# Folding the output projection phase into the attention block, with the head tiles placed in a retired query operand buffer

A Trainium2 kernel in raw Bass, reviewed for correctness before it was run.

## The reference

~~~python
import numpy as np
import jax
import jax.numpy as jnp
def _softmax(x, axis=-1):
    return jax.nn.softmax(x, axis=axis)
def _gelu(x):
    return jax.nn.gelu(x, approximate=True)
def _silu(x):
    return jax.nn.silu(x)
def _sigmoid(x):
    return jax.nn.sigmoid(x)
def _layernorm(x, axis=-1, eps=1e-05):
    m = jnp.mean(x, axis=axis, keepdims=True)
    v = jnp.var(x, axis=axis, keepdims=True)
    return (x - m) / jnp.sqrt(v + eps)
def _scatter_add(tgt, idx, src, axis=0):
    return tgt.at[idx].add(src)
def _segment_sum(src, seg, n):
    return jax.ops.segment_sum(src, seg, n)
kernel_name = 'mk_prb_d1_jaxref_r4_0ad9c4'
def setup_inputs(seed: int=0):
    np.random.seed(seed)
    _w = jnp.asarray
    def _L0_attn_setup():
        import jax, jax.numpy as jnp
        import numpy as np
        NUM_HEADS = 16
        PHI = 1.6180339887
        STRIDE = 4
        LOCAL = 8
        def _strided_allowed(S):
            i = jnp.arange(S)[:, None]
            j = jnp.arange(S)[None, :]
            return (j % STRIDE == 0) | (jnp.abs(i - j) <= LOCAL)
        key = jax.random.key(seed)
        ks = jax.random.split(key, 6)
        B, S, H = (2, 512, 256)
        scale = H ** (-0.5)
        x = jax.random.normal(ks[0], (B, S, H), jnp.float32)
        q_w = jax.random.normal(ks[1], (H, H), jnp.float32) * scale
        k_w = jax.random.normal(ks[2], (H, H), jnp.float32) * scale
        v_w = jax.random.normal(ks[3], (H, H), jnp.float32) * scale
        o_w = jax.random.normal(ks[4], (H, H), jnp.float32) * scale
        o_b = jax.random.normal(ks[5], (H,), jnp.float32) * 0.01
        unity_scale = jnp.asarray(PHI, jnp.float32)
        return {'x': x, 'q_w': q_w, 'k_w': k_w, 'v_w': v_w, 'o_w': o_w, 'o_b': o_b, 'unity_scale': unity_scale}
    _L0_attn_in = _L0_attn_setup()
    def _L0_ffn_setup():
        import jax, jax.numpy as jnp
        import numpy as np
        FP8_MAX = 448.0
        key = jax.random.key(seed)
        k_x, k_w, k_b = jax.random.split(key, 3)
        B, S, IN, OUT = (4, 2048, 256, 256)
        x = jax.random.normal(k_x, (B, S, IN), dtype=jnp.float32)
        w_fp32 = jax.random.normal(k_w, (OUT, IN), dtype=jnp.float32)
        weight_fp8 = w_fp32.astype(jnp.float8_e4m3fn).astype(jnp.float32)
        bias = jax.random.normal(k_b, (OUT,), dtype=jnp.float32)
        input_scale = jnp.ones((1,), dtype=jnp.float32)
        weight_scale = jnp.ones((1,), dtype=jnp.float32)
        return {'x': x, 'weight_fp8': weight_fp8, 'bias': bias, 'input_scale': input_scale, 'weight_scale': weight_scale}
    _L0_ffn_in = _L0_ffn_setup()
    _d = {'L0_attn_x': _L0_attn_in['x'], 'L0_attn_q_w': _L0_attn_in['q_w'], 'L0_attn_k_w': _L0_attn_in['k_w'], 'L0_attn_v_w': _L0_attn_in['v_w'], 'L0_attn_o_w': _L0_attn_in['o_w'], 'L0_attn_o_b': _L0_attn_in['o_b'], 'L0_attn_unity_scale': _L0_attn_in['unity_scale'], 'L0_ffn_weight_fp8': _L0_ffn_in['weight_fp8'], 'L0_ffn_bias': _L0_ffn_in['bias'], 'L0_ffn_input_scale': _L0_ffn_in['input_scale'], 'L0_ffn_weight_scale': _L0_ffn_in['weight_scale']}
    _x0 = _d['L0_attn_x']
    _d['L0_attn_x'] = jax.random.normal(jax.random.fold_in(jax.random.key(seed), 1), (4, 2048, 256), dtype=_x0.dtype)
    del _x0
    return _d
def reference(L0_attn_x, L0_attn_q_w, L0_attn_k_w, L0_attn_v_w, L0_attn_o_w, L0_attn_o_b, L0_attn_unity_scale, L0_ffn_weight_fp8, L0_ffn_bias, L0_ffn_input_scale, L0_ffn_weight_scale):
    def _L0_attn_ref(x, q_w, k_w, v_w, o_w, o_b, unity_scale):
        import jax, jax.numpy as jnp
        import numpy as np
        NUM_HEADS = 16
        PHI = 1.6180339887
        STRIDE = 4
        LOCAL = 8
        def _strided_allowed(S):
            i = jnp.arange(S)[:, None]
            j = jnp.arange(S)[None, :]
            return (j % STRIDE == 0) | (jnp.abs(i - j) <= LOCAL)
        B, S, H = x.shape
        NH = NUM_HEADS
        D = H // NH
        q = (x @ q_w).reshape(B, S, NH, D).transpose(0, 2, 1, 3)
        k = (x @ k_w).reshape(B, S, NH, D).transpose(0, 2, 1, 3)
        v = (x @ v_w).reshape(B, S, NH, D).transpose(0, 2, 1, 3)
        q = q * jax.nn.sigmoid(unity_scale)
        scores = jnp.einsum('bhqd,bhkd->bhqk', q, k) / jnp.sqrt(jnp.asarray(D, x.dtype))
        allowed = _strided_allowed(S)
        scores = jnp.where(allowed, scores, -jnp.inf)
        attn = jax.nn.softmax(scores, axis=-1)
        out = jnp.einsum('bhqk,bhkd->bhqd', attn, v)
        out = out.transpose(0, 2, 1, 3).reshape(B, S, H)
        return out @ o_w + o_b
    def _L0_ffn_ref(x, weight_fp8, bias, input_scale, weight_scale):
        import jax, jax.numpy as jnp
        import numpy as np
        FP8_MAX = 448.0
        x_q = jnp.clip(x / input_scale, -FP8_MAX, FP8_MAX)
        x_dq = x_q.astype(jnp.float8_e4m3fn).astype(x.dtype) * input_scale
        w_dq = weight_fp8 * weight_scale
        out = jnp.einsum('bsi,oi->bso', x_dq, w_dq) + bias
        return out
    x = L0_attn_x
    xn = _layernorm(x, axis=-1)
    x = x + _L0_attn_ref(xn, L0_attn_q_w, L0_attn_k_w, L0_attn_v_w, L0_attn_o_w, L0_attn_o_b, L0_attn_unity_scale) + _L0_ffn_ref(xn, L0_ffn_weight_fp8, L0_ffn_bias, L0_ffn_input_scale, L0_ffn_weight_scale)
    return x
_drawn_inputs = setup_inputs
def setup_inputs(seed=0):
    import zlib
    import numpy as np
    out = dict(_drawn_inputs(seed))
    spreads = {}
    factors = {'L0_attn_q_w': 8.0,
     'L0_attn_k_w': 8.0,
     'L0_attn_v_w': 8.0,
     'L0_attn_o_w': 8.0,
     'L0_attn_o_b': 200.0,
     'L0_ffn_bias': 3.561}
    for name, (base, spread) in spreads.items():
        noise = np.random.default_rng([zlib.crc32(name.encode()), seed]).standard_normal(out[name].shape)
        drawn = base * np.exp(spread * noise) if base else spread * noise
        out[name] = jnp.asarray(drawn.astype(out[name].dtype))
    for name, factor in factors.items():
        out[name] = (out[name] * factor).astype(out[name].dtype)
    return out
~~~

## The kernel before

This version passed the check below.

Parts that the change does not touch are left out, as marked.

~~~python
from contextlib import ExitStack
import concourse.bass as bass
from concourse import mybir
F32 = mybir.dt.float32
BF16 = mybir.dt.bfloat16
I32 = mybir.dt.int32
ALU = mybir.AluOpType
ACT = mybir.ActivationFunctionType
AX_X = mybir.AxisListType.X
B, S, H = 4, 2048, 256
NH, D = 16, 16
P = 128
KC = H // P
CH = 512
TT = CH // P
CPB = S // CH
G, HG = 4, 4
NIT = B * G
STEPS = NIT * CPB
STRIDE, LOCAL = 4, 8
NS = S // STRIDE
WIN = (P + 2 * LOCAL) // STRIDE * (STRIDE - 1)
WSTEP = P // STRIDE * (STRIDE - 1)
WPAD = LOCAL // STRIDE * (STRIDE - 1)
PARTS = 3
KR = 6 * D
KM = KR + PARTS
QK_LOADS = 2 * 6
VW = 2 * D
EPS = 1e-5
FP8_MAX = 448.0
FP8_MIN_NORMAL = 2.0 ** -6
ROUND = 1.5 * 2.0 ** 20
BIG = 1e30
MASKS = 3
def chunks(eng, body):
    for n in range(-1, 3):
        body(0, n)
# ... lines 39 to 41 left out
    for n in range(B * CPB - CPB - 1, B * CPB):
        body(0, n)
def load_qk(eng, dram, operands, it, par, which=("k_op", "q_op"), rows=range(6)):
    q, k = dram["qk"]
    for op, source, parts in (("k_op", k, (0, 1, 2, 0, 1, 0)), ("q_op", q, (0, 0, 0, 1, 1, 2))):
# ... lines 47 to 51 left out
def part_project(nc, io, dram, keep):
    with ExitStack() as ctx:
        def sb(name, shape, dt=F32):
            return ctx.enter_context(nc.sbuf_tensor(name, shape, dt))
        def sem(name):
            return ctx.enter_context(nc.semaphore(name))
        ps = ctx.enter_context(nc.psum_tensor("ps_project", [P, 8, CH], F32))
# ... lines 59 to 129 left out
        def _(sp):
            sp.dma_start(x_in[:, 0], x_rows[0]).then_inc(x_loaded[0], 16)
            sp.dma_start(scales[:, 0:1], io["input_scale"].partition_broadcast(P)).then_inc(scales_loaded, 16)
            sp.dma_start(scales[:, 1:2], io["weight_scale"].partition_broadcast(P)).then_inc(scales_loaded, 16)
            sp.dma_start(bias[:], io["ffn_bias"].partition_broadcast(P)).then_inc(scales_loaded, 16)
            sp.dma_start(bias_o[:], io["o_b"].partition_broadcast(P)).then_inc(scales_loaded, 16)
            sp.dma_start(keep["ident"][:], io["ident"]).then_inc(ident_loaded, 16)
            sp.dma_start(x_in[:, 1], x_rows[1]).then_inc(x_loaded[1], 16)
            for w, name in ((wq, "q_w"), (wk, "k_w"), (wv, "v_w")):
                sp.dma_start(w[:], io[name].rearrange("(k p) f -> p k f", p=P)).then_inc(w_loaded, 16)
            sp.dma_start(w8[:], io["w8T"].rearrange("(k p) f -> p k f", p=P)).then_inc(w8_loaded, 16)
            sp.dma_start(keep["unity"][:], io["unity"].partition_broadcast(P)).then_inc(rest_loaded, 16)
            sp.dma_start(max_mask_f, io["max_mask"].rearrange("m p n -> p m n")).then_inc(rest_loaded, 16)
            sp.dma_start(key_mask_f[0:WIN], io["key_mask"].rearrange("m p n -> p m n")).then_inc(rest_loaded, 16)
            sp.dma_start(keep["wo"][:], io["o_w"].rearrange("(k p) f -> p k f", p=P)).then_inc(rest_loaded, 16)
            sp.wait_ge(zeros_set, 1)
            for edge in (0, LOCAL + S):
                for half_edge in range(2):
                    rows = slice(edge + half_edge * LOCAL // 2, edge + (half_edge + 1) * LOCAL // 2)
                    sp.dma_start(dram["v"][:, rows, :].rearrange("i t w -> i (t w)"), zeros).then_inc(pads_stored, 16)
            def body(j, n):
                c = CPB * j + n
# ... lines 152 to 184 left out
        def _(pool):
            nc.gpsimd.memset(zeros, 0.0).then_inc(zeros_set, 1)
            nc.gpsimd.memset(v_sb[:, 0, :, :, D:VW], 1.0).then_inc(v_set, 1)
            nc.gpsimd.memset(v_sb[:, 1, :, :, D:VW], 1.0).then_inc(v_set, 1)
            pool.wait_ge(bias_ready, 2)
            def body(j, n):
                c = CPB * j + n
                k, k1 = n % 2, (n + 1) % 2
                if not (isinstance(c, int) and c + 1 > B * CPB - 1):
                    pool.wait_ge(x_loaded[k1], 16 * (half(j, n + 1) + 1))
                    nc.gpsimd.tensor_tensor(base[:, c + 1].rearrange("p (t f) -> p t f", t=TT), x_in[:, k1],
                                            bias[:].unsqueeze(1).broadcast_to([P, TT, H]),
                                            ALU.add).then_inc(xb_ready, 1)
                if isinstance(c, int) and c < 0:
                    return
                pool.wait_ge(power_ready, c + 1)
                nc.gpsimd.tensor_tensor(quant[:], quant[:], power[:], ALU.add).then_inc(sum_ready, 1)
                pool.wait_ge(sum_ready, c + 1)
                if not (isinstance(c, int) and c < 2):
                    pool.wait_ge(f_ready, c - 1)
                nc.gpsimd.tensor_tensor(y8[:, k], quant[:], power[:], ALU.subtract).then_inc(y8_ready, 1)
                if isinstance(c, int) and c == 0:
                    pool.wait_ge(rest_loaded, 16 * 4)
                    nc.gpsimd.tensor_copy(keep["max_mask"][:], max_mask_f).then_inc(masks_ready, 1)
                    nc.gpsimd.tensor_copy(keep["key_mask"][0:WIN], key_mask_f[0:WIN]).then_inc(masks_ready, 1)
                    nc.gpsimd.tensor_copy(keep["ident_bf"][:], keep["ident"][:]).then_inc(masks_ready, 1)
                    pool.wait_ge(masks_ready, 3)
                    pool.wait_ge(pads_stored, 16 * 4)
# ... lines 213 to 256 left out
        def _(dve):
# ... lines 258 to 269 left out
            def add_linear(c):
                dve.wait_ge(f_ready, c + 1)
                dve.wait_ge(xb_ready, c + 1)
                nc.vector.tensor_tensor(base[:, c], ps_f.rearrange("p a f -> p (a f)"), base[:, c],
                                        ALU.add).then_inc(base_ready, 1)
            def layernorm(j, n):
                c, k = CPB * j + n, n % 2
# ... lines 277 to 280 left out
                for t in range(TT):
                    last = nc.vector.bn_stats(stats[:, t], x_in[:, k, t])
                last.then_inc(stat, 1)
                dve.wait_ge(stat, done + 1)
                nc.vector.tensor_copy(counts[:], stats[:, :, 0])
                for t in range(TT):
                    last = nc.vector.bn_aggr(mv[:, t], stats[:, t])
                last.then_inc(stat, 1)
                dve.wait_ge(stat, done + 2)
                nc.vector.tensor_scalar(var[:], mv[:, :, 1], EPS, None, ALU.add).then_inc(var_ready, 1)
                dve.wait_ge(dev_ready, c + 1)
                nc.vector.reciprocal(newton[:, 0], dev[:]).then_inc(stat, 1)
# ... lines 293 to 296 left out
                dve.wait_ge(stat, done + 5)
                nc.vector.tensor_scalar(newton[:, 1], newton[:, 2], -0.5, 1.5, ALU.mult, ALU.add).then_inc(stat, 1)
                dve.wait_ge(stat, done + 6)
                nc.vector.tensor_tensor(rstd[:], newton[:, 1], newton[:, 0], ALU.mult).then_inc(stat, 1)
# ... lines 301 to 303 left out
                for t in range(TT):
                    last = nc.vector.tensor_scalar(xn[:, k, t], x_in[:, k, t], mv[:, t, 0:1],
                                                   rstd[:, t:t + 1], ALU.subtract, ALU.mult)
                last.then_inc(xn_ready, 1)
            def cut(c, k, w):
                src = (ps_q, ps_k)[w]
# ... lines 310 to 342 left out
            nc.vector.reciprocal(scales[:, 2:3], scales[:, 0:1]).then_inc(bias_ready, 1)
            nc.vector.tensor_tensor(bias[:], bias[:], bias_o[:], ALU.add).then_inc(bias_ready, 1)
            dve.wait_ge(bias_ready, 2)
            chunks(dve, body)
            add_linear(B * CPB - 1)
        @block.tensor
        def _(pe):
            pe.wait_ge(ident_loaded, 16)
            def body(j, n):
# ... lines 352 to 355 left out
                if main:
# ... lines 357 to 361 left out
                    for m in range(KC):
                        for i in range(KC):
                            last = nc.tensor.matmul(ps_q[:, m], wq[:, i, m * P:(m + 1) * P], xnT[:, k, i],
                                                    start=(i == 0), stop=(i == KC - 1))
                    last.then_inc(q_ready, 1)
                if ahead:
                    pe.wait_ge(xn_ready, c + 2)
                    if not (isinstance(c, int) and c < 1):
                        pe.wait_ge(base_ready, c)
                    for i in range(KC):
                        for t in range(TT):
                            last = nc.tensor.transpose(ps_t[:, i, t * P:(t + 1) * P],
                                                       xn[:, k1, t, i * P:(i + 1) * P], keep["ident"][:])
                    last.then_inc(t_ready, 1)
                if main:
                    if not (isinstance(c, int) and c < 1):
# ... lines 378 to 380 left out
                    for m in range(KC):
                        for cols, keys in ((slice(0, ns), grouped[:, :, :, 0]), (slice(ns, CH), grouped[:, :, :, 1:])):
                            for i in range(KC):
                                last = nc.tensor.matmul(ps_k[:, m, cols], wk[:, i, m * P:(m + 1) * P], keys[:, i],
                                                        start=(i == 0), stop=(i == KC - 1))
                    last.then_inc(k_ready, 1)
                    if not (isinstance(c, int) and c < 1):
                        pe.wait_ge(v_copied, c)
                    for t in range(TT):
                        for i in range(KC):
                            last = nc.tensor.matmul(ps_v[:, t // 2, t % 2 * H:(t % 2 + 1) * H],
                                                    xnT[:, k, i, t * P:(t + 1) * P], wv[:, i],
                                                    start=(i == 0), stop=(i == KC - 1))
                    last.then_inc(v_ready, 1)
                    if isinstance(c, int) and c == 0:
                        pe.wait_ge(w8_ready, 1)
# ... lines 397 to 401 left out
                    for t in range(TT):
                        for i in range(KC):
                            for part in range(PARTS):
                                last = nc.tensor.matmul(ps_f[:, t // 2, t % 2 * H:(t % 2 + 1) * H],
                                                        y8[:, k, i, t * P:(t + 1) * P], w8_parts[:, part, i],
                                                        start=(i == 0 and part == 0),
                                                        stop=(i == KC - 1 and part == PARTS - 1))
                    last.then_inc(f_ready, 1)
            chunks(pe, body)
ROUNDS = NS // P + 1
SU = ROUNDS * HG
S_BANKS = 4
M_AT = 1
FIRST, LAST = -2, STEPS + 1
def v_units(s):
    units = []
    for r in range(ROUNDS):
        if r == M_AT and -1 <= s and s + 1 < STEPS:
            units.append(("negmax",))
        if s + 2 < STEPS:
            units += [("max", r * HG + h) for h in range(HG)]
    return units
def part_attend(nc, dram, keep):
    before = {FIRST: 0}
    for s in range(FIRST, LAST + 1):
        before[s + 1] = before[s] + len(v_units(s))
    class Step:
        def __init__(self, j, n):
            self.j, self.n = j, n
        def at(self, d=0):
            return 2 * CPB * self.j + self.n + d
        def exists(self, d=0):
            return not isinstance(self.at(d), int) or 0 <= self.at(d) < STEPS
        def queries(self, d=0):
            return (self.n + d) % CPB
        def iteration(self, d=0):
            return 2 * self.j + (self.n + d) // CPB
        def parity(self, d=0):
            return (self.n + d) // CPB % 2
        def half_iteration(self, d=0):
            return self.j + (self.n + d) // CPB // 2
        def half(self, d=0):
            return CPB * self.j + (self.n + d) // 2
        def units(self):
            return v_units(self.n)
        def unit(self, d, i):
            return 2 * CPB * len(v_units(2)) * self.j + before[self.n + d] + i + 1
        def unit_named(self, d, kind):
            return self.unit(d, v_units(self.n + d).index(kind))
        def bank_free(self, i):
# ... lines 452 to 456 left out
            return self.unit(-1, max(u for u in range(count) if u % 3 == i))
    def steps(eng, body):
        for n in range(FIRST, 2):
            body(Step(0, n))
# ... lines 461 to 465 left out
    with ExitStack() as ctx:
        def sb(name, shape, dt=F32):
            return ctx.enter_context(nc.sbuf_tensor(name, shape, dt))
        def sem(name):
            return ctx.enter_context(nc.semaphore(name))
        ps = ctx.enter_context(nc.psum_tensor("ps_attend", [P, 8, CH], F32))
# ... lines 472 to 487 left out
        scale = sb("scale", [P, 2])
        tails_set = sem("tails_set")
        ones_set = sem("ones_set")
        scale_ready = sem("scale_ready")
        qk_loaded = keep["qk_loaded"]
        v_loaded = [sem(f"v_loaded{i}") for i in range(2)]
        s_ready = sem("s_ready")
        exp_done = sem("exp_done")
        pv_done = sem("pv_done")
        out_copied = sem("out_copied")
        u_ready = sem("u_ready")
        u_used = sem("u_used")
        top_chain = sem("top_chain")
        negmax_ready = sem("negmax_ready")
        negmax_stored = sem("negmax_stored")
        negmax_loaded = sem("negmax_loaded")
        sums_stored = sem("sums_stored")
        sums_loaded = sem("sums_loaded")
        shares_ready = sem("shares_ready")
        shares_stored = sem("shares_stored")
        shares_loaded = sem("shares_loaded")
        attn_ready = sem("attn_ready")
        attn_stored = [sem(f"attn_stored{i}") for i in range(2)]
        block = ctx.enter_context(nc.Block())
        def window(tile):
            return NS - WPAD + WSTEP * tile
        @block.gpsimd
        def _(pool):
            for par in range(2):
                nc.gpsimd.memset(k_op[par][:, HG * S:], 0.0).then_inc(tails_set, 1)
                pool.wait_ge(tails_set, par + 1)
            for par in range(2):
                nc.gpsimd.memset(k_op[par][KR:KM, 0:HG * S], 1.0).then_inc(ones_set, 1)
                pool.wait_ge(ones_set, par + 1)
            def body(st):
                if st.n >= 2:
                    par = st.n % 2
                    pool.wait_ge(shares_loaded, 16 * st.at(-1))
                    nc.gpsimd.tensor_tensor(out_rows[:, par], out_rows[:, par], share_rows[:],
                                            ALU.mult).then_inc(attn_ready, 1)
            steps(pool, body)
        @block.sync
        def _(sp):
            def load_v(it, par, windows=range(-1, STRIDE - 1)):
                v = dram["v"][it]
                for r in windows:
                    if r < 0:
                        to, src = v_op[par][:, 0:NS // P, :], v[LOCAL:LOCAL + S, :].rearrange(
                            "(c p r) w -> r p c w", p=P, r=STRIDE)[0]
                    else:
                        to = v_op[par][r:WIN:STRIDE - 1, NS // P:, :]
                        src = bass.AP(tensor=v.tensor, offset=v.offset + (1 + r) * HG * VW,
                                      ap=[[STRIDE * HG * VW, WIN // 3], [P * HG * VW, S // P], [1, HG * VW]])
                    sp.dma_start(to, src).then_inc(v_loaded[par], 16)
            load_v(0, 0)
            def load_piece(st, piece):
                place, it, par = st.queries(), st.iteration(CPB), st.parity(CPB)
                if not (st.exists() and st.exists(CPB - place)):
                    return
                if place < 2:
                    if st.n >= CPB and place == piece == 0:
                        sp.wait_ge(s_ready, SU * st.at())
                    load_qk(sp, dram, {"q_op": q_op[par], "k_op": k_op[par], "qk_loaded": qk_loaded}, it, par,
                            ("k_op", "q_op")[place:place + 1], range(3 * piece, 3 * piece + 3))
                else:
                    if st.n >= CPB and place == 2 and piece == 0:
                        sp.wait_ge(pv_done, ROUNDS * st.at(-2))
                    r = 2 * (place - 2) + piece - 1
                    load_v(it, par, range(r, r + 1))
            def body(st):
                if st.n >= 2:
                    sp.wait_ge(shares_ready, st.at(-1))
                    sp.dma_start(dram["shares"].rearrange("h (p w) -> (h p) w", w=HG * CH // P), shares[:]
                                 ).then_inc(shares_stored, 16)
                    sp.wait_ge(shares_stored, 16 * st.at(-1))
                    sp.dma_start(share_rows[:], dram["shares"].unsqueeze(1).broadcast_to([HG, VW, CH])
                                 ).then_inc(shares_loaded, 16)
                load_piece(st, 0)
                if st.n >= 2:
                    sp.wait_ge(attn_ready, st.at(-1))
                    cols = slice(st.queries(-2) * CH, (st.queries(-2) + 1) * CH)
                    sp.dma_start(dram["attn"][st.iteration(-2), :, cols], out_rows[:, st.n % 2]
                                 ).then_inc(attn_stored[st.n % 2], 16)
                if st.n >= 1 and st.exists(-1):
                    sp.wait_ge(out_copied, st.at())
                    sp.dma_start(dram["sums"], out_rows[D::VW, (st.n - 1) % 2]).then_inc(sums_stored, 16)
                load_piece(st, 1)
                if st.n >= 1 and st.exists(-1):
                    sp.wait_ge(sums_stored, 16 * st.at())
                    sp.dma_start(sums[:], dram["sums"].rearrange("h (p w) -> (h p) w", w=HG * CH // P)
                                 ).then_inc(sums_loaded, 16)
            steps(sp, body)
            for k in range(2):
                sp.wait_ge(attn_stored[k], 16 * STEPS // 2)
        @block.scalar
        def _(act):
            nc.scalar.activation(scale[:, 0:1], keep["unity"][:], ACT.Tanh, scale=0.5).then_inc(scale_ready, 1)
            act.wait_ge(scale_ready, 2)
            def copy_out(st):
                act.wait_ge(pv_done, ROUNDS * st.at())
                if st.n >= 3:
                    act.wait_ge(attn_stored[(st.n - 1) % 2], 16 * st.half(-1))
                nc.scalar.activation(out_rows[:, (st.n - 1) % 2], ps_o, ACT.Copy).then_inc(out_copied, 1)
            def body(st):
                for r in range(ROUNDS):
                    for h in range(HG):
                        if st.exists():
                            i = r * HG + h
                            act.wait_ge(s_ready, SU * st.at() + i + 1)
                            if h == 0 and st.n >= 1:
                                act.wait_ge(pv_done, ROUNDS * st.at(-1) + r + 1)
                            rows = P if r < ROUNDS - 1 else WIN
                            nc.scalar.activation(probs[0:rows, r, h], ps_s[i % S_BANKS][0:rows], ACT.Exp,
                                                 scale=scale[0:rows, 1:2]).then_inc(exp_done, 1)
                        if r == 2 and h == 0 and st.exists(-1):
                            copy_out(st)
                        if ("negmax",) in st.units() and r == 2 and h == 0:
                            par = st.n % 2
                            act.wait_ge(u_used, st.unit_named(0, ("negmax",)))
                            if st.n >= 1:
                                act.wait_ge(negmax_loaded, 16 * st.at(0))
                            act.dma_start(dram["negmax"][par].rearrange("k (t q) -> (k t) q", q=P),
                                          negmax_rows[0:HG * PARTS * TT, par]).then_inc(negmax_stored, 16)
                        if ("negmax",) in st.units() and r == 3 and h == 2:
                            cols = slice(st.queries(1) * CH, (st.queries(1) + 1) * CH)
                            act.wait_ge(negmax_stored, 16 * st.at(2))
                            act.dma_start(
                                q_op[st.parity(1)][KR:KM, :].rearrange("p (h s) -> p h s", h=HG)[:, :, cols],
                                dram["negmax"][st.n % 2].rearrange("(h a) s -> a h s", a=PARTS)
                                ).then_inc(negmax_loaded, 16)
            steps(act, body)
        @block.vector
        def _(dve):
            dve.wait_ge(scale_ready, 1)
            nc.vector.tensor_scalar(scale[:, 1:2], scale[:, 0:1], 0.5 * D ** -0.5, 0.5 * D ** -0.5, ALU.mult,
                                    ALU.add).then_inc(scale_ready, 1)
            def body(st):
                units = st.units()
                def turn_sums():
                    dve.wait_ge(sums_loaded, 16 * st.at(-1))
                    if st.n >= 3:
                        dve.wait_ge(shares_stored, 16 * st.at(-2))
                    nc.vector.reciprocal(shares[:], sums[:]).then_inc(shares_ready, 1)
                if st.n >= 2 and not units:
                    turn_sums()
                for i, unit in enumerate(units):
                    if st.n >= 2 and i == min(HG, len(units)) - 1:
# ... lines 635 to 637 left out
                    if unit[0] == "max":
# ... lines 639 to 642 left out
                        else:
                            ins = nc.vector.tensor_reduce(
                                peak[:, 1, h], src[:, 0:TT * WIN].rearrange("p (t w) -> p t w", t=TT), AX_X, ALU.max)
                    else:
                        par = st.n % 2
                        if st.n >= 1:
# ... lines 649 to 651 left out
                    ins.then_inc(u_used, 1)
                if st.exists(2):
                    dve.wait_ge(u_used, st.unit(0, len(units) - 1))
                    done = 4 * st.at(2)
                    parts = negmax[:, st.n % 2]
                    nc.vector.tensor_tensor(top[:], peak[:, 0], peak[:, 1], ALU.max).then_inc(top_chain, 1)
                    dve.wait_ge(top_chain, done + 1)
                    nc.vector.tensor_scalar(parts[:, :, 0], top[:], -1.0, None, ALU.mult).then_inc(top_chain, 1)
                    dve.wait_ge(top_chain, done + 2)
                    nc.vector.scalar_tensor_tensor(top_rest[:], top[:], -1.0, parts[:, :, 0], ALU.mult,
                                                   ALU.subtract).then_inc(top_chain, 1)
                    dve.wait_ge(top_chain, done + 3)
                    nc.vector.tensor_copy(parts[:, :, 1], top_rest[:]).then_inc(top_chain, 1)
                    dve.wait_ge(top_chain, done + 4)
                    nc.vector.tensor_tensor(parts[:, :, 2], top_rest[:], parts[:, :, 1],
                                            ALU.subtract).then_inc(negmax_ready, 1)
            steps(dve, body)
        @block.tensor
        def _(pe):
            def score(st, r, h):
                i = r * HG + h
                q, k, q0 = q_op[st.parity()], k_op[st.parity()], h * S + st.queries() * CH
                if i == 0:
                    pe.wait_ge(negmax_loaded, 16 * st.at(1))
                    if st.n == 0:
                        pe.wait_ge(ones_set, 2)
                if i >= S_BANKS or st.n >= 1:
                    pe.wait_ge(exp_done, SU * st.at() + i - S_BANKS + 1)
                if r < ROUNDS - 1:
                    ins = nc.tensor.matmul(ps_s[i % S_BANKS], k[0:KM, h * S + r * P:h * S + (r + 1) * P],
                                           q[0:KM, q0:q0 + CH], start=True, stop=True)
                else:
                    mask = {0: 0, CPB - 1: 2}.get(st.queries(), 1)
                    nc.tensor.matmul(ps_s[i % S_BANKS][0:WIN], keep["ident_bf"][0:WIN, 0:WIN], keep["key_mask"][0:WIN, mask],
                                     start=True, stop=False)
                    for t in range(TT):
                        at = h * S + window(st.queries() * TT + t)
                        ins = nc.tensor.matmul(ps_s[i % S_BANKS][0:WIN, t * P:(t + 1) * P], k[0:KM, at:at + WIN],
                                               q[0:KM, q0 + t * P:q0 + (t + 1) * P], start=False, stop=(t == TT - 1))
                ins.then_inc(s_ready, 1)
            def unit(st, i, kind, m):
                bank = ps_v[i % 3]
# ... lines 694 to 719 left out
            def weigh(st, d, r):
# ... lines 721 to 726 left out
                if r < ROUNDS - 1:
                    pe.wait_ge(exp_done, SU * st.at(d) + (r + 1) * HG)
                    for h in range(HG):
                        ins = nc.tensor.matmul(out[h * VW:(h + 1) * VW], v[:, r, h * VW:(h + 1) * VW], probs[:, r, h],
                                               start=(r == 0), stop=False)
                else:
                    pe.wait_ge(exp_done, SU * st.at(d + 1))
                    for t in range(TT):
                        tile = NS // P + st.queries(d) * TT + t
                        for h in range(HG):
                            ins = nc.tensor.matmul(out[h * VW:(h + 1) * VW, t * P:(t + 1) * P],
                                                   v[0:WIN, tile, h * VW:(h + 1) * VW],
                                                   probs[0:WIN, r, h, t * P:(t + 1) * P],
                                                   start=False, stop=(t == TT - 1))
                ins.then_inc(pv_done, 1)
            def body(st):
                units = list(enumerate(st.units()))
                def next_unit():
                    i, u = units.pop(0)
                    unit(st, i, u[0], u[-1])
                for r in range(ROUNDS):
                    if r == M_AT and units and units[0][1] == ("negmax",):
                        next_unit()
                    for h in range(HG):
                        if st.exists():
                            score(st, r, h)
                        if units and units[0][1][0] == "max":
                            next_unit()
                    if r >= 2 and st.exists():
                        weigh(st, 0, r - 2)
                    if r < 2 and st.exists(-1):
                        weigh(st, -1, r + 3)
            pe.wait_ge(tails_set, 2)
            steps(pe, body)
def part_finish(nc, io, dram, keep, out):
    with ExitStack() as ctx:
        def sb(name, shape, dt=F32):
            return ctx.enter_context(nc.sbuf_tensor(name, shape, dt))
        def sem(name):
            return ctx.enter_context(nc.semaphore(name))
        ps = ctx.enter_context(nc.psum_tensor("ps_finish", [P, 8, CH], F32))
        ps_y = [ps[:, 2 * i:2 * i + 2] for i in range(4)]
        heads = sb("heads", [P, CPB, KC, CH])
        heads_loaded = [sem(f"heads_loaded{i}") for i in range(CPB)]
        y_ready = sem("y_ready")
        total_ready = sem("total_ready")
        out_stored = sem("out_stored")
        base = keep["base"].rearrange("p (c t) f -> p c (t f)", t=TT)
        out_rows = out.rearrange("b (c t p) f -> (b c) p t f", t=TT, p=P)
        block = ctx.enter_context(nc.Block())
        @block.sync
        def _(sp):
            def load(j, n):
                for i in range(KC):
                    rows = dram["attn"][bass.ds(j * G + 2 * i, 2), :, n * CH:(n + 1) * CH].rearrange(
                        "g (h r) s -> (g h) r s", r=VW)
                    sp.dma_start(heads[:, n, i], rows[:, 0:D]).then_inc(heads_loaded[n], 16)
            for n in range(CPB):
                load(0, n)
            with sp.Fori(1, B) as j:
                for n in range(CPB):
                    sp.wait_ge(y_ready, CPB * j + n - CPB + 1)
                    load(j, n)
        @block.tensor
        def _(pe):
            def body(j, n):
                c = CPB * j + n
                pe.wait_ge(heads_loaded[n], 16 * KC * (j + 1))
                if not isinstance(j, int):
                    pe.wait_ge(total_ready, c - CPB + 1)
                for t in range(TT):
                    for i in range(KC):
                        last = nc.tensor.matmul(ps_y[n][:, t // 2, t % 2 * H:(t % 2 + 1) * H],
                                                heads[:, n, i, t * P:(t + 1) * P], keep["wo"][:, i],
                                                start=(i == 0), stop=(i == KC - 1))
                last.then_inc(y_ready, 1)
            for n in range(CPB):
                body(0, n)
            with pe.Fori(1, B) as j:
                for n in range(CPB):
                    body(j, n)
        @block.vector
        def _(dve):
            with dve.Fori(0, B) as j:
                for n in range(CPB):
                    c = CPB * j + n
                    dve.wait_ge(y_ready, c + 1)
                    nc.vector.tensor_tensor(base[:, c], ps_y[n].rearrange("p a f -> p (a f)"), base[:, c],
                                            ALU.add).then_inc(total_ready, 1)
        @block.scalar
        def _(act):
            with act.Fori(0, B) as j:
                for n in range(CPB):
                    c = CPB * j + n
                    act.wait_ge(total_ready, c + 1)
                    act.dma_start(out_rows[c], keep["base"].rearrange("p (c t) f -> p c t f", t=TT)[:, c]
                                  ).then_inc(out_stored, 16)
            act.wait_ge(out_stored, 16 * B * CPB)
def build(nc, io, out):
    dram = {
        "qk": [nc.dram_tensor(f"{n}_parts_dram", [PARTS, NIT, HG * D, S], BF16).ap() for n in "qk"],
        "v": nc.dram_tensor("v_dram", [NIT, LOCAL + S + LOCAL, HG * VW], F32).ap(),
        "attn": nc.dram_tensor("attn_dram", [NIT, HG * VW, S], F32).ap(),
        "sums": nc.dram_tensor("sums_dram", [HG, CH], F32).ap(),
        "shares": nc.dram_tensor("shares_dram", [HG, CH], F32).ap(),
        "negmax": nc.dram_tensor("negmax_dram", [2, HG * PARTS, CH], BF16).ap(),
    }
    with ExitStack() as ctx:
        def sb(name, shape, dt=F32):
            return ctx.enter_context(nc.sbuf_tensor(name, shape, dt))
        keep = {
            "ident": sb("ident", [P, P]),
            "ident_bf": sb("ident_bf", [P, P], BF16),
            "max_mask": sb("max_mask", [P, MASKS, TT * WIN], BF16),
            "key_mask": sb("key_mask", [P, MASKS, CH], BF16),
            "base": sb("base", [P, B * S // P, H]),
            "q_op": sb("q_op0", [P, HG * S], BF16),
            "k_op": sb("k_op0", [P, HG * S + 2 * WPAD], BF16),
            "qk_loaded": [ctx.enter_context(nc.semaphore(f"qk_loaded{i}")) for i in range(2)],
            "wo": sb("wo", [P, KC, H]),
            "unity": sb("unity", [P, 1]),
        }
        part_project(nc, io, dram, keep)
        part_attend(nc, dram, keep)
        part_finish(nc, io, dram, keep, out)
def kernel(L0_attn_x, L0_attn_q_w, L0_attn_k_w, L0_attn_v_w, L0_attn_o_w, L0_attn_o_b, L0_attn_unity_scale,
           L0_ffn_weight_fp8, L0_ffn_bias, L0_ffn_input_scale, L0_ffn_weight_scale):
    import numpy as np
    import concourse.bacc as bacc
    from concourse.bass_utils import run_bass_kernel_spmd
    q = np.arange(P)
    key = np.arange(WIN)
    rel = STRIDE * (key // 3) + 1 + key % 3 - LOCAL
    near = np.abs(rel[:, None] - q[None, :]) <= LOCAL
    seen = np.stack([np.stack([near] * TT, 1)] * MASKS)
    seen[0, :, 0] &= (rel >= 0)[:, None]
    seen[MASKS - 1, :, TT - 1] &= (rel < P)[:, None]
    key_mask = np.where(seen, np.float32(0), np.float32(-BIG)).reshape(MASKS, WIN, CH)
    max_mask = np.where(seen.transpose(0, 3, 2, 1), np.float32(0), np.float32(-BIG)).reshape(MASKS, P, TT * WIN)
    def columns(w):
        w = np.asarray(w).reshape(H, KC, G // KC, HG, D)
        return np.ascontiguousarray(w.transpose(0, 1, 2, 4, 3)).reshape(H, H)
    arrays = {
        "x": np.asarray(L0_attn_x),
# ... lines 871 to 885 left out
    io = {n: nc.dram_tensor(f"in_{n}", a.shape, mybir.dt.from_np(a.dtype), kind="ExternalInput").ap()
          for n, a in arrays.items()}
    out = nc.dram_tensor("out", [B, S, H], F32, kind="ExternalOutput").ap()
# ... lines 889 to 892 left out
~~~

## The change

The separate finishing block is removed, and its head loads, output-projection matmuls, additions into `base` and stores run at the end of the attention block. Batch 0's head rows are prefetched by the sync engine during the last attention iteration, when `q_op[0]` is no longer needed, and the head tiles live in an F32 view of that buffer. The scalar queue loads the later batches and the sync queue stores the results. The projection alternates between two PSUM bank pairs; no barrier between blocks and no extra SBUF is needed.

~~~diff
--- before.py
+++ after.py
@@ -420,9 +420,9 @@
             units.append(("negmax",))
         if s + 2 < STEPS:
             units += [("max", r * HG + h) for h in range(HG)]
     return units
-def part_attend(nc, dram, keep):
+def part_attend(nc, dram, keep, out):
     before = {FIRST: 0}
     for s in range(FIRST, LAST + 1):
         before[s + 1] = before[s] + len(v_units(s))
     class Step:
@@ -507,8 +507,20 @@
         shares_stored = sem("shares_stored")
         shares_loaded = sem("shares_loaded")
         attn_ready = sem("attn_ready")
         attn_stored = [sem(f"attn_stored{i}") for i in range(2)]
+        heads_loaded = [sem(f"heads_loaded{i}") for i in range(CPB)]
+        y_ready = sem("y_ready")
+        total_ready = sem("total_ready")
+        out_stored = sem("out_stored")
+        heads = q_op[0][:].bitcast(F32).rearrange("p (n i q) -> p n i q", n=CPB, i=KC)
+        ps_y = [ps[:, 2 * i:2 * i + 2] for i in range(2)]
+        base = keep["base"].rearrange("p (c t) f -> p c (t f)", t=TT)
+        out_tiles = out.rearrange("b (c t p) f -> (b c) p t f", t=TT, p=P)
+        def load_heads(eng, b, n, i):
+            rows = dram["attn"][bass.ds(b * G + 2 * i, 2), :, n * CH:(n + 1) * CH].rearrange(
+                "g (h r) s -> (g h) r s", r=VW)
+            eng.dma_start(heads[:, n, i], rows[:, 0:D]).then_inc(heads_loaded[n], 16)
         block = ctx.enter_context(nc.Block())
         def window(tile):
             return NS - WPAD + WSTEP * tile
         @block.gpsimd
@@ -541,11 +553,17 @@
                     sp.dma_start(to, src).then_inc(v_loaded[par], 16)
             load_v(0, 0)
             def load_piece(st, piece):
                 place, it, par = st.queries(), st.iteration(CPB), st.parity(CPB)
-                if not (st.exists() and st.exists(CPB - place)):
+                if st.exists() and not st.exists(CPB - place):
+                    if place == piece == 0:
+                        sp.wait_ge(s_ready, SU * (STEPS - CPB))
+                        for k in range(2):
+                            sp.wait_ge(attn_stored[k], 16 * G * CPB // 2)
+                    load_heads(sp, 0, place, piece)
+                elif not st.exists():
                     return
-                if place < 2:
+                elif place < 2:
                     if st.n >= CPB and place == piece == 0:
                         sp.wait_ge(s_ready, SU * st.at())
                     load_qk(sp, dram, {"q_op": q_op[par], "k_op": k_op[par], "qk_loaded": qk_loaded}, it, par,
                             ("k_op", "q_op")[place:place + 1], range(3 * piece, 3 * piece + 3))
@@ -576,10 +594,13 @@
                     sp.wait_ge(sums_stored, 16 * st.at())
                     sp.dma_start(sums[:], dram["sums"].rearrange("h (p w) -> (h p) w", w=HG * CH // P)
                                  ).then_inc(sums_loaded, 16)
             steps(sp, body)
-            for k in range(2):
-                sp.wait_ge(attn_stored[k], 16 * STEPS // 2)
+            with sp.Fori(0, B * CPB) as c:
+                sp.wait_ge(total_ready, c + 1)
+                sp.dma_start(out_tiles[c], keep["base"].rearrange("p (c t) f -> p c t f", t=TT)[:, c]
+                             ).then_inc(out_stored, 16)
+            sp.wait_ge(out_stored, 16 * B * CPB)
         @block.scalar
         def _(act):
             nc.scalar.activation(scale[:, 0:1], keep["unity"][:], ACT.Tanh, scale=0.5).then_inc(scale_ready, 1)
             act.wait_ge(scale_ready, 2)
@@ -615,8 +636,22 @@
                                 q_op[st.parity(1)][KR:KM, :].rearrange("p (h s) -> p h s", h=HG)[:, :, cols],
                                 dram["negmax"][st.n % 2].rearrange("(h a) s -> a h s", a=PARTS)
                                 ).then_inc(negmax_loaded, 16)
             steps(act, body)
+            for k in range(2):
+                act.wait_ge(attn_stored[k], 16 * (B - 1) * G * CPB // 2)
+            with act.Fori(1, B - 1) as j:
+                for n in range(CPB):
+                    act.wait_ge(y_ready, CPB * j + n - CPB + 1)
+                    for i in range(KC):
+                        load_heads(act, j, n, i)
+            for n in range(CPB):
+                act.wait_ge(y_ready, (B - 2) * CPB + n + 1)
+                if n == 0:
+                    for k in range(2):
+                        act.wait_ge(attn_stored[k], 16 * STEPS // 2)
+                for i in range(KC):
+                    load_heads(act, B - 1, n, i)
         @block.vector
         def _(dve):
             dve.wait_ge(scale_ready, 1)
             nc.vector.tensor_scalar(scale[:, 1:2], scale[:, 0:1], 0.5 * D ** -0.5, 0.5 * D ** -0.5, ALU.mult,
@@ -665,8 +700,14 @@
                     dve.wait_ge(top_chain, done + 4)
                     nc.vector.tensor_tensor(parts[:, :, 2], top_rest[:], parts[:, :, 1],
                                             ALU.subtract).then_inc(negmax_ready, 1)
             steps(dve, body)
+            with dve.Fori(0, B) as j:
+                for n in range(CPB):
+                    c = CPB * j + n
+                    dve.wait_ge(y_ready, c + 1)
+                    nc.vector.tensor_tensor(base[:, c], ps_y[n % 2].rearrange("p a f -> p (a f)"), base[:, c],
+                                            ALU.add).then_inc(total_ready, 1)
         @block.tensor
         def _(pe):
             def score(st, r, h):
                 i = r * HG + h
@@ -755,74 +796,28 @@
                     if r >= 2 and st.exists():
                         weigh(st, 0, r - 2)
                     if r < 2 and st.exists(-1):
                         weigh(st, -1, r + 3)
-            pe.wait_ge(tails_set, 2)
-            steps(pe, body)
-def part_finish(nc, io, dram, keep, out):
-    with ExitStack() as ctx:
-        def sb(name, shape, dt=F32):
-            return ctx.enter_context(nc.sbuf_tensor(name, shape, dt))
-        def sem(name):
-            return ctx.enter_context(nc.semaphore(name))
-        ps = ctx.enter_context(nc.psum_tensor("ps_finish", [P, 8, CH], F32))
-        ps_y = [ps[:, 2 * i:2 * i + 2] for i in range(4)]
-        heads = sb("heads", [P, CPB, KC, CH])
-        heads_loaded = [sem(f"heads_loaded{i}") for i in range(CPB)]
-        y_ready = sem("y_ready")
-        total_ready = sem("total_ready")
-        out_stored = sem("out_stored")
-        base = keep["base"].rearrange("p (c t) f -> p c (t f)", t=TT)
-        out_rows = out.rearrange("b (c t p) f -> (b c) p t f", t=TT, p=P)
-        block = ctx.enter_context(nc.Block())
-        @block.sync
-        def _(sp):
-            def load(j, n):
-                for i in range(KC):
-                    rows = dram["attn"][bass.ds(j * G + 2 * i, 2), :, n * CH:(n + 1) * CH].rearrange(
-                        "g (h r) s -> (g h) r s", r=VW)
-                    sp.dma_start(heads[:, n, i], rows[:, 0:D]).then_inc(heads_loaded[n], 16)
-            for n in range(CPB):
-                load(0, n)
-            with sp.Fori(1, B) as j:
-                for n in range(CPB):
-                    sp.wait_ge(y_ready, CPB * j + n - CPB + 1)
-                    load(j, n)
-        @block.tensor
-        def _(pe):
-            def body(j, n):
+            def project(j, n):
                 c = CPB * j + n
                 pe.wait_ge(heads_loaded[n], 16 * KC * (j + 1))
-                if not isinstance(j, int):
-                    pe.wait_ge(total_ready, c - CPB + 1)
+                if isinstance(c, int) and c < 2:
+                    pe.wait_ge(exp_done, SU * STEPS)
+                else:
+                    pe.wait_ge(total_ready, c - 1)
                 for t in range(TT):
                     for i in range(KC):
-                        last = nc.tensor.matmul(ps_y[n][:, t // 2, t % 2 * H:(t % 2 + 1) * H],
+                        last = nc.tensor.matmul(ps_y[n % 2][:, t // 2, t % 2 * H:(t % 2 + 1) * H],
                                                 heads[:, n, i, t * P:(t + 1) * P], keep["wo"][:, i],
                                                 start=(i == 0), stop=(i == KC - 1))
                 last.then_inc(y_ready, 1)
+            pe.wait_ge(tails_set, 2)
+            steps(pe, body)
             for n in range(CPB):
-                body(0, n)
+                project(0, n)
             with pe.Fori(1, B) as j:
                 for n in range(CPB):
-                    body(j, n)
-        @block.vector
-        def _(dve):
-            with dve.Fori(0, B) as j:
-                for n in range(CPB):
-                    c = CPB * j + n
-                    dve.wait_ge(y_ready, c + 1)
-                    nc.vector.tensor_tensor(base[:, c], ps_y[n].rearrange("p a f -> p (a f)"), base[:, c],
-                                            ALU.add).then_inc(total_ready, 1)
-        @block.scalar
-        def _(act):
-            with act.Fori(0, B) as j:
-                for n in range(CPB):
-                    c = CPB * j + n
-                    act.wait_ge(total_ready, c + 1)
-                    act.dma_start(out_rows[c], keep["base"].rearrange("p (c t) f -> p c t f", t=TT)[:, c]
-                                  ).then_inc(out_stored, 16)
-            act.wait_ge(out_stored, 16 * B * CPB)
+                    project(j, n)
 def build(nc, io, out):
     dram = {
         "qk": [nc.dram_tensor(f"{n}_parts_dram", [PARTS, NIT, HG * D, S], BF16).ap() for n in "qk"],
         "v": nc.dram_tensor("v_dram", [NIT, LOCAL + S + LOCAL, HG * VW], F32).ap(),
@@ -846,10 +841,9 @@
             "wo": sb("wo", [P, KC, H]),
             "unity": sb("unity", [P, 1]),
         }
         part_project(nc, io, dram, keep)
-        part_attend(nc, dram, keep)
-        part_finish(nc, io, dram, keep, out)
+        part_attend(nc, dram, keep, out)
 def kernel(L0_attn_x, L0_attn_q_w, L0_attn_k_w, L0_attn_v_w, L0_attn_o_w, L0_attn_o_b, L0_attn_unity_scale,
            L0_ffn_weight_fp8, L0_ffn_bias, L0_ffn_input_scale, L0_ffn_weight_scale):
     import numpy as np
     import concourse.bacc as bacc
~~~

## The check

The check is the build for the chip, then a run in the instruction-level simulator with its race detector on. The run must end, and the outputs must be finite and agree with the reference within bounds. The ways it can end:

A. it passes
B. a data race: two accesses to the same memory (SBUF, PSUM or DRAM) that nothing orders, a PSUM bank conflict among them
C. a semaphore race: a wait that different increments can meet, or an increment or clear that is not ordered with a wait and can change what the wait sees
D. deadlock or hang: instructions wait on each other for ever, whether the build finds the cycle, the simulator stops, or the run times out
E. NaN or inf turns up in an output or on the way
F. wrong values: finite, but they differ from the reference by more than the check allows
G. a read of memory that was never written or still holds another tile's data, or an access out of bounds
H. the build refuses the kernel: no space, an operand or instruction that the hardware rules do not allow, or a check of the builder such as low-precision accumulation
I. the chip stops the program with an error

## The review, before the run

Constants: STEPS = 64, CPB = 4, SU = 20, KC = 2. The last iteration is steps 60 to 63.

**`q_op[0]` reused as `heads`.** The buffer holds 8192 bf16, or 16 KiB per partition. `heads` is 4·2·512 F32, also 16 KiB. Iteration 15 has parity 1, so steps 60 to 63 read `q_op[1]`.
- The max units run two steps ahead, so their last use of parity 0 is at step 57, for step 59.
- The negmax load writes `q_op[st.parity(1)]`. At step 58 it targets step 59 (parity 0), and from step 59 on it targets parity 1. The PE waits for that load before scoring step 59.
- Hence `sp.wait_ge(s_ready, SU * (STEPS - CPB))`, which is 1200, covers every earlier reader and writer. It equals the existing `SU * st.at()` rule at step 60.

**`load_piece` branches.** Steps -2, -1, 64 and 65 return as before. In the loop `exists` is always true, so the old path is taken. Steps 60 to 63 call `load_heads(sp, 0, place, piece)` with pieces 0 and 1, giving 32 on each `heads_loaded[n]`.

**DRAM `attn`.**
- Batch 0 is steps 0 to 15, eight stores per parity. The wait is 16·4·4/2 = 128.
- Batches 1 and 2 need steps up to 47, 24 stores per parity. The wait is 384.
- Batch 3 needs all 32 per parity. The wait is 512.
- Stores on one semaphore never overlap, because `copy_out` waits for the previous store from the same `out_rows` half. Each threshold therefore names definite stores.

**`heads_loaded`.** SP increments it for batch 0 and ACT for batches 1 to 3. ACT's load for (j, n) follows `y_ready` ≥ 4j+n-3, which is the matmul that waited for the previous 32 and read that slot. The explicit last batch waits for 8+n+1, which is `project(2, n)`. The two queues' increments are thus ordered, and the PE wait `16 * KC * (j + 1)` cannot be met early.

**PSUM.** `ps_y` takes banks 0 to 3 in two pairs.
- For c < 2 the PE waits for `exp_done` at 1280, so every exp has left the score banks.
- Later it waits for `total_ready` ≥ c-1, meaning tile c-2 has been added. CPB is even, so `n % 2` equals c's parity.
- If max banks lay in this range they would also be drained, because step 63's scores depend on the last negmax.
- Only `ps_o` would be exposed, since ACT's last `copy_out` at step 64 is not covered by `exp_done`. The layout lines are hidden. Four score banks, three unit banks and one output bank in naming order put it at bank 7.
- Each half-bank group finishes before the next `start`, so the bit clearing that the Trainium skill describes in "PSUM — Partial Sum Buffer" harms no open group.

**Deadlock.** At step 60 SP has already waited for `shares_ready` 59, which DVE produces inside step 60 after PE unit work of that step. The new `s_ready` wait is therefore already met or nearly so. SP issues all batch 0 loads and all attention stores before it waits for `total_ready`. The remaining chain is SP loads, PE, DVE, then SP stores, with ACT refilling after `y_ready`. No cycle exists.

**Stores.** SP's loop over 16 tiles waits for `total_ready` c+1 after DVE's update of `base[:, c]`. The final wait is 256 = 16·16.

**Names.** The new parameter `out` meets `out[h * VW:(h + 1) * VW]` in `weigh`. That name is presumably local there (an alias of `ps_o`), as `v` is. `out_tiles` avoids the SBUF `out_rows`.

**Build.** No SBUF is added and there are seven more semaphores. The loops on SP, ACT, DVE and PE follow the first one in sequence. `.bitcast(F32)` must halve the last dimension of a bf16 view. That is the natural meaning, but no visible line shows it in use.

**Numerics.** The F32 operands, the matmul order and the additions are unchanged.

**Least trust.** The `heads` alias built by `bitcast`, and the unseen bank of `ps_o`. Everything visible closes.

Chances: A 0.81, B 0.05, C 0.03, D 0.02, E 0.005, F 0.025, G 0.015, H 0.04, I 0.005.

Forecast: A

## The result

The version passed the check.

## Why

The check passed with the race detector on. The visible lines close most of the risky places.

**`q_op[0]` as `heads`.** Iteration 15 has parity 1, so steps 60 to 63 read `q_op[1]`. The sync engine waits `sp.wait_ge(s_ready, SU * (STEPS - CPB))`, which is 20 · 60 = 1200 score units, so step 59 is fully scored. The max units run two steps ahead, so the last one on parity 0 is at step 57, earlier in PE order. The last negmax DMA into the buffer, for step 59, is also covered, because `pe.wait_ge(negmax_loaded, 16 * st.at(1))` precedes that step's scores. One step less in the wait (1180) would name only step 58's scores. The order against step 59 would then rest on the sync engine's earlier `shares_ready` wait at step 60, which the vector engine meets after PE unit work that follows step 59's scores.

**DRAM `attn`.** The three thresholds are 128, 384 and 512 per parity. They match 8, 24 and 32 stores of 16. The stores on one semaphore do not overlap: `copy_out` waits `16 * st.half(-1)` before it overwrites that half of `out_rows`, so the previous store has landed. Loading batch 3 after only the 384 wait would have left its reads unordered against the last stores.

**`heads` slots.** In ACT's loop the wait `CPB * j + n - CPB + 1` is the `y_ready` count after `project(j - 1, n)`. The explicit last batch waits `(B - 2) * CPB + n + 1`, which is `project(2, n)`. Each PE wait, `16 * KC * (j + 1)`, asks for the full count of both loads. Increments from the next batch cannot arrive early, because ACT reloads only after that matmul. A wait lower by one would have admitted an overwrite of a slot still being read.

**PSUM pairs.** `pe.wait_ge(total_ready, c - 1)` means tile c - 2, the previous user of the pair, has been added. For c < 2, `pe.wait_ge(exp_done, SU * STEPS)` is 1280, so every exp has read its score bank. The max and negmax banks are drained too, since step 63's scores depend on the last negmax load. The PE has already waited for the same count in the last `weigh`, at step 64 (`pe.wait_ge(exp_done, SU * st.at(d + 1))`, also 1280), so the wait in `project` restates an order that was already there. Copying the old wait `c - CPB + 1` would have been wrong: that suited four pairs, and with two it frees a pair before it is added.

**Progress.** The sync engine issues the batch 0 loads and all attention stores, interleaved, before the store loop that waits on `total_ready`. The PE's first two projections wait for those loads and `exp_done`. ACT's reloads wait for `y_ready` and for attention stores that the sync engine issues before that loop. No waiter is needed by its own holder.

**Stores.** The wait `total_ready` ≥ c + 1 precedes the store of `base[:, c]`, and 16 · 16 = 256 ends the program.

**What stays open.** The bank of `ps_o` lies in lines left out. ACT's last `copy_out`, at step 64, is not covered by `exp_done`, so safety there needs `ps_o` to lie outside banks 0 to 3 or some unseen order. The pass agrees with that but does not display the layout. No run with any wait removed is shown, so each slip above is not run.

## On a chip

A chip run is not shown: the pass does not settle DMA timing. The code does wait for full counts of 16 per DMA, which the Trainium skill ("DMA: Bandwidth & Descriptors") gives as the only sign that all data has landed.

## The review in hindsight

The review was right. What decided it was treating the removed block boundary as a set of accesses that now need a semaphore, and counting each one: 1200 for the last parity-0 score, 128, 384 and 512 for the attention stores, 1280 for the exps, and `c - 1` for the two-pair rotation.

It also placed its distrust well. The `bitcast` view and the bank of `ps_o` were points no visible line closed; the local name `out` in `weigh` was another. The build accepted the first. The run raised no race on the second, though the bank itself is still unseen, so "put it at bank 7" remains an inference from names and not a reading.

No real flaw was found in its counts. It did not note that the last `weigh` already waits for 1280.

## What to carry to other kernels

When a block is folded into the one before it, list every buffer, DRAM tensor and PSUM bank that the block boundary used to order, and find what now orders each one that both parts still touch: here, a semaphore wait with a counted threshold. When a rotation shrinks, here from four bank pairs to two, the reuse wait must shrink its distance with it. When a retired buffer takes a new role, list the main consumer, every reader that runs ahead and every side writer, and check that the wait covers each of them; here it names the main consumer, the scores of step 59, which follow the max units in PE order and before which the PE waits for the last negmax load.
